# A change to a kernel

A Trainium2 kernel in Tile for eight cores. Each change is traced through the code before it is run; then its result is given, and at the end why.

## The inputs

From the reference program:

~~~python
kernel_name = 'mk_macaron_d1_jaxref_r8_b5c540'
~~~

The reference program's inputs, by name, type and shape, before any split over the cores:

~~~text
L0_attn_hidden_states: bfloat16 [2, 1024, 128]
L0_attn_in_proj_w: bfloat16 [128, 512]
L0_attn_conv_w: bfloat16 [256, 4]
L0_attn_conv_b: bfloat16 [256]
L0_attn_x_proj_w: bfloat16 [256, 96]
L0_attn_dt_proj_w: bfloat16 [64, 256]
L0_attn_dt_bias: bfloat16 [256]
L0_attn_A_log: bfloat16 [256, 16]
L0_attn_D_param: bfloat16 [256]
L0_attn_out_proj_w: bfloat16 [256, 128]
L0_ffn_Wg: bfloat16 [128, 8]
L0_ffn_bg: bfloat16 [8]
L0_ffn_W1: bfloat16 [8, 128, 512]
L0_ffn_b1: bfloat16 [8, 512]
L0_ffn_W2: bfloat16 [8, 512, 128]
L0_ffn_b2: bfloat16 [8, 128]
L0_ffn_gamma: bfloat16 [128]
L0_ffn_beta: bfloat16 [128]
~~~

## The kernel

This version passes the check below. Lines that stand in the diff are not repeated here, as marked.

~~~python
import concourse.bass as bass
from concourse import mybir
AF = mybir.ActivationFunctionType
OP = mybir.AluOpType
AX = mybir.AxisListType
BF = mybir.dt.bfloat16
F32 = mybir.dt.float32
T = 256
E, C, DFF = 8, 4, 512
DI, DN, DTR = 256, 16, 64
GRP = [list(range(8))]
def input_shard_spec():
    return {}
def kernel(tc, ins, outs):
    nc = tc.nc
    out = outs[0]
    i = {k.replace("L0_attn_", "a_").replace("L0_ffn_", "f_"): v for k, v in ins.items()}
    pid = nc.partition_id()
    with (
        tc.sbuf_pool(name="sb", bufs=1) as sb,
        tc.sbuf_pool(name="wk", bufs=2) as wk,
        tc.sbuf_pool(name="hb", bufs=4) as hbp,
        tc.psum_pool(name="pa", bufs=2) as pa,
        tc.psum_pool(name="pb", bufs=3) as pb,
        tc.psum_pool(name="pc", bufs=1) as pc,
    ):
        V, S, G, P = nc.vector, nc.scalar, nc.gpsimd, nc.tensor
        def bc(ap, shape):
            return ap.to_broadcast(shape)
        alog = sb.tile([128, 2, DN], BF, name="alog")
        S.dma_start(out=alog[:], in_=i["a_A_log"][:, :].rearrange("(t p) n -> p t n", p=128))
        xs = sb.tile([128, 2, 128], BF, name="xs")
        xh = sb.tile([3, 128], BF, name="xh")
        xall = i["a_hidden_states"][:, :, :].flatten_outer_dims()
        nc.sync.dma_start(out=xs[:], in_=xall[bass.ds(pid * T, T), :].rearrange("(p b) d -> p b d", b=2))
        w1 = sb.tile([128, E, DFF], BF, name="w1")
        w1b = sb.tile([128, E, DFF], BF, name="w1b")
        w1p = sb.tile([128, E, DFF], BF, name="w1p")
        w2 = sb.tile([128, E, C, 128], BF, name="w2")
        wg_b = sb.tile([128, E], BF, name="wg_b")
        bg_b = sb.tile([128, E], BF, name="bg_b")
        def ld_w1(q, es):
            q.dma_start(out=w1[:, es, :], in_=i["f_W1"][es, :, :].rearrange("e d f -> d e f"))
        def ld_w1b(q, es):
            q.dma_start(out=w1b[:, es, :], in_=i["f_W1"][es, 127, :].partition_broadcast(128))
        def ld_w2(q, es):
# ... lines 47 to 65 stand in the diff
        eps = sb.tile([128, 1], F32, name="eps")
        V.memset(eps[:], 1e-5)
        ones = sb.tile([128, 512], BF, name="ones")
        V.memset(ones[:], 1.0)
        m8 = sb.tile([128, 8], F32, name="m8")
        V.memset(m8[:], 1.0)
        V.memset(m8[:, 0:1], 0.0)
        V.memset(m8[:, 4:5], 0.0)
        xt1 = sb.tile([128, 2, 128], BF, name="xt1")
        V.memset(xt1[96:128], 1.0)
        xth = sb.tile([128, 4], BF, name="xth")
        V.memset(xth[96:128], 1.0)
        xt2 = sb.tile([128, 2, 128], BF, name="xt2")
        V.memset(xt2[96:128], 1.0)
        own = sb.tile([128, 1], F32, name="own")
        V.tensor_copy(own[:], m8[:, bass.ds(pid, 1)])
        wrm = pb.tile([128, 512], F32, name="wrm", tag="b")
        for k in range(10):
            P.matmul(wrm[:], lhsT=ones[:, 0:128], rhs=ones[:], start=True, stop=True)
        vec_b = sb.tile([128, 3, 2], BF, name="vec_b")
        gb_b = sb.tile([128, 2, 128], BF, name="gb_b")
        b2_b = sb.tile([E, 128], BF, name="b2_b")
        G.dma_start(out=gb_b[:, 0, :], in_=i["f_gamma"][:].partition_broadcast(128))
        G.dma_start(out=gb_b[:, 1, :], in_=i["f_beta"][:].partition_broadcast(128))
        G.dma_start(out=b2_b[:], in_=i["f_b2"][:, :])
        for k, nm in enumerate(("a_conv_b", "a_dt_bias", "a_D_param")):
            G.dma_start(out=vec_b[:, k, :], in_=i[nm][:].rearrange("(t p) -> p t", p=128))
        xw = sb.tile([128, 2, DTR + 2 * DN], BF, name="xw")
        nc.sync.dma_start(out=xw[:], in_=i["a_x_proj_w"][:, :].rearrange("(t p) n -> p t n", p=128))
        dtw = sb.tile([DTR, DI], BF, name="dtw")
        nc.sync.dma_start(out=dtw[:], in_=i["a_dt_proj_w"][:, :])
        inw = sb.tile([128, 2 * DI], BF, name="inw")
        nc.sync.dma_start(out=inw[:], in_=i["a_in_proj_w"][:, :])
        cw_b = sb.tile([128, DI, 4], BF, name="cw_b")
        nc.sync.dma_start(out=cw_b[:], in_=i["a_conv_w"][:, :].partition_broadcast(128))
        ow = sb.tile([128, 2, 128], BF, name="ow")
        nc.sync.dma_start(out=ow[:], in_=i["a_out_proj_w"][:, :].rearrange("(t p) n -> p t n", p=128))
        aexp = sb.tile([128, 2, DN], F32, name="aexp")
        dum = sb.tile([128, 1], F32, name="dum")
        def preload(func, dep):
            S.activation(dum[0:dep.shape[0]], dep, func, scale=0.0)
        preload(AF.Exp, eps[:])
        S.activation(aexp[:], alog[:], AF.Exp)
        preload(AF.Sqrt, aexp[:, 0, 0:1])
        def stats(srcs, n, np_, tag, after=None, late=False):
            st = wk.tile([128, n, 6], F32, name="st" + tag, tag="st" + tag)
            mv = wk.tile([128, n, 2], F32, name="mv" + tag, tag="mv" + tag)
            for s in range(n):
                V.bn_stats(st[0:np_, s, :], srcs[s])
            for s in range(n):
                V.bn_aggr(mv[0:np_, s, :], st[0:np_, s, :])
            sd = wk.tile([128, n], F32, name="sd" + tag, tag="sd" + tag)
            rs = wk.tile([128, n], F32, name="rs" + tag, tag="rs" + tag)
            S.activation(sd[0:np_], mv[0:np_, :, 1], AF.Sqrt, bias=eps[0:np_, 0:1])
            def recip():
                V.reciprocal(rs[0:np_], sd[0:np_])
            if after:
                preload(after, sd[0:np_, 0:1])
            if late:
                return mv, rs, recip
            recip()
            return mv, rs
        def ln_res(dst, src, n, np_, tag, res, tmp):
            mv, rs, recip = stats([src[:, s, :] for s in range(n)], n, np_, tag, late=True)
            for s in range(n):
                V.scalar_tensor_tensor(tmp[:, s, :], src[:, s, :], mv[0:np_, s, 0:1], gam[0:np_, 0, :], op0=OP.subtract, op1=OP.mult)
            recip()
            for s in range(n):
                V.scalar_tensor_tensor(dst[:, s, :], tmp[:, s, :], rs[0:np_, s:s + 1], res[:, s, :], op0=OP.mult, op1=OP.add)
        def norm(dst, src, mv, rs, s, np_=128):
            return V.tensor_scalar(dst, src, mv[0:np_, s, 0:1], rs[0:np_, s:s + 1], op0=OP.subtract, op1=OP.mult)
        def gate(l, n):
            t = lambda nm, w: wk.tile([128, n, w], F32, name=nm, tag=nm)
            mx = t("mx", 8)
            for s in range(n):
                V.max(mx[:, s, :], l[:, s, :])
            lm = t("lm", E)
            V.tensor_tensor(lm[:], l[:], bc(mx[:, :, 0:1], [128, n, E]), op=OP.subtract)
            th = t("th", E)
            S.activation(th[:], lm[:], AF.Tanh, scale=0.5)
            mk = t("mk", E)
            V.tensor_tensor(mk[:], l[:], bc(mx[:, :, 1:2], [128, n, E]), op=OP.is_ge)
            den = t("den", E)
            V.tensor_scalar(den[:], th[:], -1.0, 1.0, op0=OP.mult, op1=OP.add)
            V.reciprocal(den[:], den[:])
            ex = t("ex", E)
            V.scalar_tensor_tensor(ex[:], th[:], 1.0, den[:], op0=OP.add, op1=OP.mult)
            em = t("em", E)
            V.tensor_tensor(em[:], mk[:], ex[:], op=OP.mult)
            s1, s2 = t("s1", 1), t("s2", 1)
            V.tensor_reduce(s1[:, :, 0], ex[:], axis=AX.X, op=OP.add)
            V.tensor_reduce(s2[:, :, 0], em[:], axis=AX.X, op=OP.add)
            V.scalar_tensor_tensor(s2[:], s1[:], 1e-8, s2[:], op0=OP.mult, op1=OP.add)
            V.reciprocal(s2[:], s2[:])
            cw = t("cw", E)
            V.tensor_tensor(cw[:], em[:], bc(s2[:], [128, n, E]), op=OP.mult)
            return cw
        def w1_expert(dst, e, rhs):
            for c in range(C):
# ... lines 165 to 264 stand in the diff
                P.transpose(ohp[:], ohs[:], idf[:])
                self.o = wk.tile([3, 128], F32, name="oho", tag="oho")
                V.tensor_copy(self.o[:], ohp[:])
        wgf = sb.tile([128, E], F32, name="wgf")
        bgf = sb.tile([128, E], F32, name="bgf")
# ... lines 270 to 293 stand in the diff
        xhres = sb.tile([3, 128], F32, name="xhres")
# ... lines 295 to 309 stand in the diff
            V.tensor_tensor(dst.rearrange("p n (a b) -> p n a b", b=2), bc(idb[:].rearrange("p (a b) -> p a b", b=2).unsqueeze(1), [128, n, 64, 2]),
                            bc(src2.unsqueeze(2), [128, n, 64, 2]), op=OP.mult)
        def prep(e):
            if e == 0:
                V.tensor_copy(idb[:], idf[:])
# ... lines 315 to 350 stand in the diff
        xmp = pb.tile([128, 3, 128], BF, name="xmp", tag="b")
        xT = sb.tile([128, 4 + T], BF, name="xT")
        n1 = wk.tile([128, 2, 128], F32, name="n1", tag="n1")
        nh = wk.tile([3, 2, 128], F32, name="nh", tag="nh")
        xmh = sb.tile([3, 128], BF, name="xmh")
        ln_res(nh[:, 1:2, :], halo.o[:].unsqueeze(1), 1, 3, "h", xhres[:].unsqueeze(1), nh[:, 0:1, :])
        ln_res(x1, acc1, 2, 128, "a", xres, n1)
        mvh, rsh = stats([nh[:, 1, :]], 1, 3, "h")
        norm(xmh[:], nh[:, 1, :], mvh, rsh, 0, 3)
        mv, rs = stats([x1[:, s, :] for s in range(2)], 2, 128, "a", after=AF.Silu)
        for s in range(2):
            norm(xm[:, s, :], x1[:, s, :], mv, rs, s)
            P.transpose(xmp[:, s, :], xm[:, s, :], idb[:])
        P.transpose(xmp[:, 2, 0:3], xmh[:], idb[0:3, 0:3])
        xTs = xT[:, 4:4 + T].rearrange("p (t s) -> p s t", s=2)
        V.tensor_scalar(xT[:, 1:4], xmp[:, 2, 0:3], own[:, 0:1], None, op0=OP.mult)
        xc = V.tensor_copy(xTs, xmp[:, 0:2, :])
        with tc.issue_after(xc.ins):
            diag(diagA[:, 1], DN, aneg2[:, 1])
        zp = pb.tile([128, 2, T], F32, name="zp", tag="b")
        for t in range(2):
            P.matmul(zp[:, t, :], lhsT=inw[:, DI + t * 128:DI + (t + 1) * 128], rhs=xT[:, 4:4 + T], start=True, stop=True)
        sz = sb.tile([128, 2, T], BF, name="sz")
        S.activation(sz[:], zp[:], AF.Silu)
        up = [pb.tile([128, T], F32, name=f"up{t}", tag="b") for t in range(2)]
        u = sb.tile([128, 2, T], BF, name="u")
        for t in range(2):
            for k in (3, 2, 1, 0):
                P.matmul(up[t][:], lhsT=wk4[:, k, t * 128:(t + 1) * 128], rhs=xT[:, 1 + k:1 + k + T], start=(k == 3), stop=(k == 0))
            S.activation(u[:, t, :], up[t][:], AF.Silu, bias=vec[:, 0, t:t + 1])
        preload(AF.Softplus, u[:, 1, T - 1:T])
        dt = sb.tile([128, 2, T], BF, name="dt")
        for t in range(2):
            dtp = pb.tile([128, T], F32, name="dtp", tag="b")
            for k in range(2):
                P.matmul(dtp[:], lhsT=wdt[:, k, t * 128:(t + 1) * 128], rhs=u[:, k, :], start=(k == 0), stop=(k == 1))
            S.activation(dt[:, t, :], dtp[:], AF.Softplus, bias=vec[:, 1, t:t + 1])
        preload(AF.Exp, dt[:, 1, T - 1:T])
        dtu = sb.tile([128, 2, T], BF, name="dtu")
        dtuT = sb.tile([128, 2, 2, 128], BF, name="dtuT")
        cum = sb.tile([128, 2, T], BF, name="cum")
        hs = sb.tile([128, 2, DN, T], BF, name="hs")
        hc = sb.tile([128, 2, DN, T], BF, name="hc")
        ec = sb.tile([128, 2, 4, 4, T], BF, name="ec")
        crep = sb.tile([128, T], BF, name="crep")
# ... lines 396 to 402 stand in the diff
            for t in range(2):
                P.matmul(btp[:, b, :], lhsT=u[:, t, b * 128:(b + 1) * 128], rhs=xw[:, t, DTR:DTR + DN], start=(t == 0), stop=(t == 1))
        V.tensor_copy(bT[:], bc(btp[:].unsqueeze(3), [128, 2, DN, 2]))
        for b in range(2):
            diag(dB[:, b, 0:8], 8, bT[:, b, 0:8])
            G.tensor_tensor(dB[:, b, 8:16], bc(idb[:].unsqueeze(1), [128, 8, 128]), bc(bT[:, b, 8:16, 0:1], [128, 8, 128]), op=OP.mult)
        bcp = pb.tile([128, T], F32, name="bcp", tag="b")
# ... lines 410 to 416 stand in the diff
        def exp_dA(t, g):
            for h in range(2):
                n0 = 4 * g + 2 * h
                ap = pb.tile([128, 2, T], F32, name="ap", tag="b")
                for k in range(2):
                    P.matmul(ap[:, k, :], lhsT=diagA[:, t, n0 + k, :], rhs=dt[:, t, :], start=True, stop=True)
                S.activation(dA[:, t, n0:n0 + 2, 1:T], ap[:, :, 1:T], AF.Exp)
        db = {}
        ns = lambda g: slice(4 * g, 4 * g + 4)
        def mm_db(t, g):
            db[t, g] = pa.tile([128, 4, T], F32, name="db", tag="a")
            for h in range(2):
                for b in range(2):
                    P.matmul(db[t, g][:, 2 * h:2 * h + 2, b * 128:(b + 1) * 128], lhsT=dtuT[:, t, b, :],
                             rhs=dB[:, b, 4 * g + 2 * h:4 * g + 2 * h + 2, :], start=True, stop=True)
        def scan(t, g):
            fl = lambda a: a.rearrange("p n t -> p (n t)")
            V.tensor_tensor_scan(fl(hs[:, t, ns(g), :]), fl(dA[:, t, ns(g), :]), fl(db[t, g][:]), 0.0, op0=OP.mult, op1=OP.add)
        def ec_(eng, t, c):
            eng.tensor_tensor(ec[:, t, c], ec[:, t, c], bc(crep[:].unsqueeze(1), [128, 4, T]), op=OP.mult)
        def hc_(eng, t, g):
            eng.tensor_tensor(hc[:, t, ns(g), :], hs[:, t, ns(g), :], bcast[:, ns(g), :], op=OP.mult)
        def cum_(t):
            V.tensor_tensor_scan(cum[:, t, :], ones[:, 0:T], dt[:, t, :], 0.0, op0=OP.mult, op1=OP.add)
# ... lines 441 to 450 stand in the diff
                ep = pb.tile([128, 2, T], F32, name="ep", tag="b")
                q = 2 * (c // 2) + b
# ... lines 453 to 464 stand in the diff
                dup = pc.tile([128, 2, 128], BF, name="dup", tag="c")
                for b in range(2):
                    P.transpose(dup[:, b, :], dtu[:, t, b * 128:(b + 1) * 128], idb[:])
# ... lines 468 to 479 stand in the diff
                if j == 3:
                    V.tensor_copy(snd[:, 0, 0], hs[:, 0, :, T - 1])
                    S.activation(pz[:], pz[:], AF.Exp)
                    V.tensor_scalar(snd[:, 1], pz[:], own[:, 0:1], None, op0=OP.mult)
                if j == 6:
                    V.tensor_copy(snd[:, 0, 1, 0:12], hs[:, 1, 0:12, T - 1])
                if j + 2 < 8:
                    exp_dA(*seq[j + 2])
                exp_E(*seq[j])
                if j < 6:
                    ec_(G, *seq[j])
                if j in (1, 3, 5):
                    c_copy(j // 2)
                if j == 6:
                    c_copy(3)
                if j == 2:
                    hc_(G, 0, 0)
                if j + 2 < 8:
                    mm_db(*seq[j + 2])
            V.tensor_copy(snd[:, 0, 1, 12:16], hs[:, 1, 12:16, T - 1])
        preload(AF.Sqrt, ec[:, 1, 3, 3, T - 1:T])
        with tc.collective(replica_groups=GRP, shared_outs=[gat[:, 3:11, :]], sems=1) as cc:
# ... lines 502 to 509 stand in the diff
        for t, g in seq:
            if (t, g) != (0, 0):
                hc_(V, t, g)
            y_sum(t, g)
        ec_(V, 1, 2)
        ec_(V, 1, 3)
        rec = sb.tile([128, 3, 64], F32, name="rec")
        hin = sb.tile([128, 32], F32, name="hin")
        with tc.high_priority():
            V.tensor_copy(rec[:], gat[:, bass.ds(pid, 3), :])
            V.tensor_tensor(hin[:], rec[:, 0, 0:32], rec[:, 1, 32:64], op=OP.mult)
            V.tensor_tensor(hin[:], hin[:], rec[:, 1, 0:32], op=OP.add)
            V.tensor_tensor(hin[:], hin[:], rec[:, 2, 32:64], op=OP.mult)
            hib = sb.tile([128, 2, 8, DN], BF, name="hib")
            wide = lambda a: bc(a.rearrange("p (t n) -> p t n", t=2).unsqueeze(2), [128, 2, 8, DN])
            V.tensor_tensor(hib[:], wide(hin[:]), wide(rec[:, 2, 0:32]), op=OP.add)
            wp = pc.tile([128, 8, 4, 8], F32, name="wp", tag="c")
            for t in range(2):
                P.matmul(wp[:, 4 * t:4 * t + 4].rearrange("p q r k -> p (q r k)"), lhsT=hib[:, t].rearrange("p k n -> p (k n)"), rhs=idb[:], start=True, stop=True)
            V.tensor_tensor(w32[:].rearrange("p q (r x) -> p q r x", x=40)[:, :, :, 0:8], wp[:],
                            bc(m16o[:].unsqueeze(1).unsqueeze(1), [128, 8, 4, 8]), op=OP.mult)
        yg = sb.tile([128, 2, T], BF, name="yg")
        for t in range(2):
            for r in range(4):
                for q in range(4):
                    c, k = jmap[t, q, r]
                    P.matmul(yp[t][32 * q:32 * q + 32, :], lhsT=w32[:, 4 * t + q, 32 * r:32 * r + 32], rhs=ec[:, t, c, k, :],
                             start=False, stop=False, skip_group_check=True, tile_position=(0, 32 * q))
            P.matmul(yp[t], lhsT=idb[:], rhs=du[:, t, :], start=False, stop=True, skip_group_check=True)
            V.tensor_tensor(yg[:, t, :], yp[t], sz[:, t, :], op=OP.mult)
        op = pc.tile([128, 2, 128], F32, name="op", tag="c")
        for s in range(2):
            for t in range(2):
                P.matmul(op[:, s, :], lhsT=yg[:, t, s::2], rhs=ow[:, t, :], start=(t == 0), stop=(t == 1))
        x2 = sb.tile([128, 2, 128], F32, name="x2")
# ... lines 545 to 552 stand in the diff
        for s in range(2):
            norm(xn[:, s, :], x2[:, s, :], mv, rs, s)
            P.transpose(xtp[:, s, :], xn[:, s, :], idf[:])
        xr2 = sb.tile([128, 2, 128], F32, name="xr2")
        G.tensor_tensor(xr2[:], x2[:], bc(gam[:, 1, :].unsqueeze(1), [128, 2, 128]), op=OP.add)
        acc2 = sb.tile([128, 2, 128], F32, name="acc2")
        moe(xn, xtp, xt2, 2, acc2, 0)
        yo = sb.tile([128, 2, 128], BF, name="yo")
        n2 = wk.tile([128, 2, 128], F32, name="n2", tag="n1")
        ln_res(yo, acc2, 2, 128, "a", xr2, n2)
        fin = sb.tile([128, 8, 256], BF, name="fin")
        with tc.collective(replica_groups=GRP, shared_outs=[fin[:]], sems=1) as cc:
            (recv,) = cc.sems
            inc = cc.remote_dma_broadcast_einops(fin[:], yo[:].rearrange("p s d -> p (s d)"), remote_sem=recv, repeat="R p f -> S p R f")
            cc.wait_inc(recv, inc, acquire=[fin[:]])
        nc.sync.dma_start(out=out[:, :, :].rearrange("b (r p s) d -> p (b r) (s d)", r=4, s=2), in_=fin[:])
~~~

## The check

Each version is built for the chip and then run in the instruction-level simulator with its race detector on. The run must end, and the outputs must be finite and agree with the reference within bounds. A version can fail by a data race, a semaphore race, a deadlock, NaN or inf, wrong values, a read of memory that it has not written, or a refusal by the build. The simulator fills memory that was never written with NaN and refuses most reads of bytes that still belong to an earlier tile. Tile gives a tile its slot at its first write; tiles of one tag take their slots in the order in which the code first writes them, while other ready work may be reordered; a deadlock over slots is found when the kernel is built.

## Change 1, to the kernel above

~~~diff
--- before.py
+++ after.py
@@ -47,19 +47,18 @@
             q.dma_start(out=w2[:, es, :, :], in_=i["f_W2"][es, :, :].rearrange("e (p c) d -> p e c d", c=C))
         e0, e1 = slice(0, 1), slice(1, 2)
         ld_w1(S, e0)
+        nc.sync.dma_start(out=xh[:], in_=xall[bass.ds(((pid + 7) % 8) * T + (T - 3), 3), :])
         ld_w1b(nc.sync, e0)
+        nc.sync.dma_start(out=w1p[127:128, :, :], in_=i["f_b1"][:, :].unsqueeze(0))
         ld_w1(nc.sync, e1)
-        nc.sync.dma_start(out=w1p[127:128, :, :], in_=i["f_b1"][:, :].unsqueeze(0))
         ld_w1b(nc.sync, e1)
         G.dma_start(out=wg_b[:], in_=i["f_Wg"][:, :])
         G.dma_start(out=bg_b[:], in_=i["f_bg"][:].partition_broadcast(128))
-        nc.sync.dma_start(out=xh[:], in_=xall[bass.ds(((pid + 7) % 8) * T + (T - 3), 3), :])
-        ld_w2(nc.sync, slice(0, 2))
-        for g in range(1, 4):
-            es = slice(2 * g, 2 * g + 2)
-            ld_w1(nc.sync, es)
-            ld_w1b(nc.sync, es)
-            ld_w2(nc.sync, es)
+        for g in range(4):
+            if g < 3:
+                ld_w1(nc.sync, slice(2 * g + 2, 2 * g + 4))
+                ld_w1b(nc.sync, slice(2 * g + 2, 2 * g + 4))
+            ld_w2(nc.sync, slice(2 * g, 2 * g + 2))
         idf = sb.tile([128, 128], F32, name="idf")
         G.memset(idf[:], 0.0)
         G.affine_select(out=idf[:], in_=idf[:], compare_op=OP.not_equal, fill=1.0, base=0, pattern=[[-1, 128]], channel_multiplier=1)
@@ -165,100 +164,111 @@
                 P.matmul(dst(c), lhsT=w1p[:, e, c::C], rhs=rhs, start=True, stop=True)
         hps = {}
         def moe(xn, xtp, xt, n, acc, warm, prep=None, halo=None):
-            xc = V.tensor_copy(xt[0:127], xtp[0:127, 0:2, :])
+            V.tensor_copy(xt[0:127], xtp[0:127, 0:2, :])
             xtf = wk.tile([128, n, 128], F32, name="xtf", tag="xtf")
             S.activation(xtf[:, 0:2, :], xtp[:, 0:2, :], AF.Copy)
             if halo:
-                with tc.issue_after(xc.ins):
-                    xhp = halo.norm()
-                    V.tensor_copy(xth[0:127, 0:3], xhp[0:127, 0:3])
-                    V.tensor_copy(xtf[:, 2, :], xhp[:])
+                V.tensor_copy(xth[0:127, 0:3], halo.xt[0:127, 0:3])
+                V.tensor_copy(xtf[:, 2, :], halo.xt[:])
+                w1_sub(V, e1)
             rhs = xt[:].rearrange("p s t -> p (s t)")
             hp = {}
             def w1m(e):
-                hp[e] = pa.tile([128, C, T], F32, name="hp", tag="a")
-                w1_expert(lambda c: hp[e][:, c, :], e, rhs)
-            w1m(0)
-            lg = pc.tile([128, n, E], F32, name="lg", tag="c")
-            for s in range(n):
-                P.matmul(lg[:, s, :], lhsT=xtf[:, s, :], rhs=wgf[:], start=True, stop=True)
-            l = wk.tile([128, n, E], F32, name="l", tag="l")
-            V.tensor_tensor(l[:], lg[:], bc(bgf[:].unsqueeze(1), [128, n, E]), op=OP.add)
-            cw = gate(l, n)
-            ct = last = None
-            hs = {}
-            for e in range(E):
-                if e > 0:
-                    w1m(e)
+                if e < E:
+                    hp[e] = pa.tile([128, C, T], F32, name="hp", tag="a")
+                    w1_expert(lambda c: hp[e][:, c, :], e, rhs)
+            with tc.manual_schedule(engines={mybir.EngineType.PE}):
+                w1m(0)
+                lg = pc.tile([128, n, E], F32, name="lg", tag="c")
+                for s in range(n):
+                    P.matmul(lg[:, s, :], lhsT=xtf[:, s, :], rhs=wgf[:], start=True, stop=True)
+                w1m(1)
+                l = wk.tile([128, n, E], F32, name="l", tag="l")
+                V.tensor_tensor(l[:], lg[:], bc(bgf[:].unsqueeze(1), [128, n, E]), op=OP.add)
+                cw = gate(l, n)
+                ct = last = None
+                hs = {}
+                for e in range(E):
+                    hs[e] = hbp.tile([128, C, T], BF, name="h", tag="h")
+                    S.activation(hs[e][:], hp[e][:], AF.Gelu)
+                    w1m(e + 2)
+                    if halo and e == 6:
+                        halo.w1(1)
+                    yp = pb.tile([128, 2, 128], F32, name="yp", tag="b")
+                    for s in range(2):
+                        for c in range(C):
+                            P.matmul(yp[:, s, :], lhsT=hs[e][:, c, s * 128:(s + 1) * 128], rhs=w2[:, e, c, :], start=(c == 0), stop=(c == C - 1))
+                    for s in range(2):
+                        if e == 0:
+                            V.tensor_scalar(acc[:, s, :], yp[:, s, :], cw[:, s, e:e + 1], None, op0=OP.mult)
+                        else:
+                            last = V.scalar_tensor_tensor(acc[:, s, :], yp[:, s, :], cw[:, s, e:e + 1], acc[:, s, :], op0=OP.mult, op1=OP.add)
+                    if prep:
+                        if last is None:
+                            prep(e)
+                        else:
+                            with tc.issue_after(last.ins):
+                                prep(e)
+                    if e == 3:
+                        ctp = pc.tile([E, n, 128], F32, name="ctp", tag="c")
+                        for s in range(n):
+                            P.transpose(ctp[:, s, :], cw[:, s, :], idf[:])
+                        ct = wk.tile([E, n, 128], BF, name="ct", tag="ct")
+                        V.tensor_copy(ct[:], ctp[:])
+                    if e == 4:
+                        b2t = pc.tile([128, 2, 128], F32, name="b2t", tag="c")
+                        for s in range(2):
+                            P.matmul(b2t[:, s, :], lhsT=ct[:, s, :], rhs=b2_b[:], start=True, stop=True)
+                        V.tensor_tensor(acc[:], acc[:], b2t[:], op=OP.add)
+                        if halo:
+                            halo.cw(cw)
+                    if halo and e == 5:
+                        halo.w1(0)
+                    if halo and e == 6:
+                        halo.w2(0, ct)
+                fin = hs[E - 1]
                 if halo:
-                    halo.w1(e)
-                hs[e] = hbp.tile([128, C, T], BF, name="h", tag="h")
-                S.activation(hs[e][:], hp[e][:], AF.Gelu)
-                if halo and e % 4 == 3:
-                    halo.gelu(e // 4, cw)
-                yp = pb.tile([128, 2, 128], F32, name="yp", tag="b")
-                for s in range(2):
+                    halo.w2(1, ct)
+                    with tc.issue_after(halo.last.ins):
+                        preload(AF.Sqrt, fin[:, C - 1, T - 1:T])
+                    halo.out()
+                else:
+                    preload(AF.Sqrt, fin[:, C - 1, T - 1:T])
+                if warm:
+                    wrm = pc.tile([128, 512], F32, name="wrm", tag="c")
+                    for k in range(warm):
+                        P.matmul(wrm[:], lhsT=fin[:, 0, 0:128], rhs=ones[:], start=True, stop=True)
+        class Halo:
+            parts = (range(0, 6), range(6, 8))
+            def __init__(self, mv, rs):
+                norm(xnh[0:3], xh[:], mv, rs, 0, 3)
+                self.xt = pc.tile([128, 128], F32, name="xhp", tag="c")
+                P.transpose(self.xt[:], xnh[:], idf[:])
+                self.hw = {}
+            def cw(self, cw):
+                cd = wk.tile([3, E, 3], F32, name="cd", tag="cd")
+                V.tensor_tensor(cd[:], bc(cw[0:3, 2, :].unsqueeze(2), [3, E, 3]), bc(idf[0:3, 0:3].unsqueeze(1), [3, E, 3]), op=OP.mult)
+                cbp = pc.tile([128, E, 3], F32, name="cbp", tag="c")
+                P.matmul(cbp[:].rearrange("p e t -> p (e t)"), lhsT=onef[:], rhs=cd[:].rearrange("p e t -> p (e t)"), start=True, stop=True)
+                self.cb = wk.tile([128, E, 3], F32, name="cb", tag="cb")
+                V.tensor_copy(self.cb[:], cbp[:])
+            def w1(self, k):
+                es = self.parts[k]
+                hh = pc.tile([128, len(es), C, 3], F32, name="hh", tag="c")
+                for j, e in enumerate(es):
+                    w1_expert(lambda c: hh[:, j, c, :], e, xth[:, 0:3])
+                hg = wk.tile([128, len(es), C, 3], BF, name="hg", tag=f"hg{k}")
+                self.last = S.activation(hg[:], hh[:], AF.Gelu)
+                self.hw[k] = wk.tile([128, len(es), C, 3], BF, name="hw", tag=f"hw{k}")
+                V.tensor_tensor(self.hw[k][:], hg[:], bc(self.cb[:, es[0]:es[-1] + 1, :].unsqueeze(2), [128, len(es), C, 3]), op=OP.mult)
+            def w2(self, k, ct):
+                if k == 0:
+                    self.oh = pb.tile([128, 3], F32, name="oh", tag="b")
+                    P.matmul(self.oh[:], lhsT=b2_b[:], rhs=ct[:, 2, 0:3], start=True, stop=False)
+                for j, e in enumerate(self.parts[k]):
                     for c in range(C):
-                        P.matmul(yp[:, s, :], lhsT=hs[e][:, c, s * 128:(s + 1) * 128], rhs=w2[:, e, c, :], start=(c == 0), stop=(c == C - 1))
-                for s in range(2):
-                    if e == 0:
-                        V.tensor_scalar(acc[:, s, :], yp[:, s, :], cw[:, s, e:e + 1], None, op0=OP.mult)
-                    else:
-                        last = V.scalar_tensor_tensor(acc[:, s, :], yp[:, s, :], cw[:, s, e:e + 1], acc[:, s, :], op0=OP.mult, op1=OP.add)
-                if prep:
-                    if last is None:
-                        prep(e)
-                    else:
-                        with tc.issue_after(last.ins):
-                            prep(e)
-                if e == 2:
-                    ctp = pc.tile([E, n, 128], F32, name="ctp", tag="c")
-                    for s in range(n):
-                        P.transpose(ctp[:, s, :], cw[:, s, :], idf[:])
-                    ct = wk.tile([E, n, 128], BF, name="ct", tag="ct")
-                    V.tensor_copy(ct[:], ctp[:])
-                    b2t = pc.tile([128, 2, 128], F32, name="b2t", tag="c")
-                    for s in range(2):
-                        P.matmul(b2t[:, s, :], lhsT=ct[:, s, :], rhs=b2_b[:], start=True, stop=True)
-                    V.tensor_tensor(acc[:], acc[:], b2t[:], op=OP.add)
-            if halo:
-                halo.w2(ct)
-            preload(AF.Sqrt, hs[E - 1][:, C - 1, T - 1:T])
-            wrm = pc.tile([128, 512], F32, name="wrm", tag="c")
-            for k in range(warm):
-                P.matmul(wrm[:], lhsT=hs[E - 1][:, 0, 0:128], rhs=ones[:], start=True, stop=True)
-        class Halo:
-            def __init__(self):
-                self.hh = {}
-                self.hw = {}
-            def norm(self):
-                mvh, rsh = stats([xh[:]], 1, 3, "h", after=AF.Gelu)
-                norm(xnh[0:3], xh[:], mvh, rsh, 0, 3)
-                xhp = pc.tile([128, 128], F32, name="xhp", tag="c")
-                P.transpose(xhp[:], xnh[:], idf[:])
-                return xhp
-            def w1(self, e):
-                if e % 4 == 0:
-                    self.hh[e // 4] = pc.tile([128, 4, C, 3], F32, name="hh", tag="c")
-                w1_expert(lambda c: self.hh[e // 4][:, e % 4, c, :], e, xth[:, 0:3])
-            def gelu(self, k, cw):
-                hg = wk.tile([128, 4, C, 3], BF, name="hg", tag="hg")
-                S.activation(hg[:], self.hh[k][:], AF.Gelu)
-                if k == 0:
-                    cd = wk.tile([3, E, 3], F32, name="cd", tag="cd")
-                    V.tensor_tensor(cd[:], bc(cw[0:3, 2, :].unsqueeze(2), [3, E, 3]), bc(idf[0:3, 0:3].unsqueeze(1), [3, E, 3]), op=OP.mult)
-                    cbp = pc.tile([128, E, 3], F32, name="cbp", tag="c")
-                    P.matmul(cbp[:].rearrange("p e t -> p (e t)"), lhsT=onef[:], rhs=cd[:].rearrange("p e t -> p (e t)"), start=True, stop=True)
-                    self.cb = wk.tile([128, E, 3], F32, name="cb", tag="cb")
-                    V.tensor_copy(self.cb[:], cbp[:])
-                self.hw[k] = wk.tile([128, 4, C, 3], BF, name="hw", tag="hw")
-                V.tensor_tensor(self.hw[k][:], hg[:], bc(self.cb[:, 4 * k:4 * k + 4, :].unsqueeze(2), [128, 4, C, 3]), op=OP.mult)
-            def w2(self, ct):
-                self.oh = pc.tile([128, 3], F32, name="oh", tag="c")
-                P.matmul(self.oh[:], lhsT=b2_b[:], rhs=ct[:, 2, 0:3], start=True, stop=False)
-                for e in range(E):
-                    for c in range(C):
-                        P.matmul(self.oh[:], lhsT=w2[:, e, c, :], rhs=self.hw[e // 4][:, e % 4, c, :], start=False, stop=(e == E - 1 and c == C - 1))
+                        P.matmul(self.oh[:], lhsT=w2[:, e, c, :], rhs=self.hw[k][:, j, c, :], start=False, stop=(e == E - 1 and c == C - 1))
+            def out(self):
                 ohs = wk.tile([128, 3], F32, name="ohs", tag="ohs")
                 V.tensor_copy(ohs[:], self.oh[:])
                 ohp = pc.tile([3, 128], F32, name="ohp", tag="c")
@@ -270,24 +280,30 @@
         onef = sb.tile([3, 128], F32, name="onef")
         xnh = sb.tile([128, 128], F32, name="xnh")
         def w1_sub(eng, es):
-            eng.tensor_tensor(w1p[0:127, es], w1[0:127, es], w1b[0:127, es], op=OP.subtract)
+            return eng.tensor_tensor(w1p[0:127, es], w1[0:127, es], w1b[0:127, es], op=OP.subtract)
+        G.memset(xnh[:], 0.0)
+        gat = sb.tile([128, 11, 64], F32, name="gat")
+        G.memset(gat[:, 0:3, :], 0.0)
+        w32 = sb.tile([128, 8, 160], BF, name="w32")
+        G.memset(w32[:], 0.0)
+        dA = sb.tile([128, 2, DN, T], F32, name="dA")
+        G.memset(dA[:, :, :, 0:1], 0.0)
         mv, rs = stats([xs[:, 0, :], xs[:, 1, :]], 2, 128, "a")
+        mvh, rsh = stats([xh[:]], 1, 3, "h", after=AF.Gelu)
         xn = wk.tile([128, 2, 128], F32, name="xn", tag="xn")
         xtp = pb.tile([128, 2, 128], F32, name="xtp", tag="b")
         for s in range(2):
             nrm = norm(xn[:, s, :], xs[:, s, :], mv, rs, s)
             P.transpose(xtp[:, s, :], xn[:, s, :], idf[:])
         with tc.issue_after(nrm.ins):
+            halo = Halo(mvh, rsh)
             w1_sub(V, e0)
             V.tensor_copy(wgf[:], wg_b[:])
             V.tensor_copy(bgf[:], bg_b[:])
         V.memset(onef[:], 1.0)
-        G.memset(xnh[:], 0.0)
-        w1_sub(G, e1)
-        for e in range(2, E):
-            w1_sub(G, slice(e, e + 1))
+        for e in (2, 3, 4, 6):
+            wsub = w1_sub(G, slice(e, e + 1))
         idb = sb.tile([128, 128], BF, name="idb")
-        id32 = sb.tile([128, 32], BF, name="id32")
         m16 = sb.tile([128, 8], F32, name="m16")
         gam = sb.tile([128, 2, 128], F32, name="gam")
         xres = sb.tile([128, 2, 128], F32, name="xres")
@@ -295,15 +311,13 @@
         vec = sb.tile([128, 3, 2], F32, name="vec")
         aneg = sb.tile([128, 2, DN], F32, name="aneg")
         diagA = sb.tile([128, 2, DN, 128], BF, name="diagA")
-        selA = sb.tile([128, 2, 4, 8, DN], BF, name="selA")
+        selA = w1[:].rearrange("p e f -> p (e f)").rearrange("p (t j n) -> p t j n", t=2, n=DN)
+        dB = w1b[:].rearrange("p e f -> p (e f)").rearrange("p (b n j) -> p b n j", b=2, n=DN)
         xb4 = sb.tile([128, 2, 4, 32], BF, name="xb4")
         xc8 = sb.tile([128, 2, 8, DN], BF, name="xc8")
         wk4 = sb.tile([128, 4, DI], BF, name="wk4")
         xwT = sb.tile([DTR, 2, 128], BF, name="xwT")
         wdt = sb.tile([128, 2, DI], BF, name="wdt")
-        dA = sb.tile([128, 2, DN, T], F32, name="dA")
-        gat = sb.tile([128, 11, 64], F32, name="gat")
-        w32 = sb.tile([128, 8, 160], BF, name="w32")
         m16o = sb.tile([128, 8], F32, name="m16o")
         aneg2 = sb.tile([128, 2, DN, 2], BF, name="aneg2")
         def diag(dst, n, src2):
@@ -315,36 +329,34 @@
                 V.tensor_scalar(gam[:], gb_b[:], 0.5, None, op0=OP.mult)
                 V.tensor_scalar(aneg[:], aexp[:], -1.0, None, op0=OP.mult)
                 V.tensor_copy(aneg2[:], bc(aneg[:].unsqueeze(3), [128, 2, DN, 2]))
-                G.tensor_tensor(wk4[:], bc(inw[:, 0:DI].unsqueeze(1), [128, 4, DI]), cw_b[:].rearrange("p c k -> p k c"), op=OP.mult)
-                G.tensor_tensor(xhres[:], xh[:], gam[0:3, 1, :], op=OP.add)
-                G.tensor_tensor(xres[:], xs[:], bc(gam[:, 1, :].unsqueeze(1), [128, 2, 128]), op=OP.add)
+                with tc.issue_after(wsub.ins):
+                    G.tensor_tensor(xhres[:], xh[:], gam[0:3, 1, :], op=OP.add)
+                    G.tensor_tensor(xres[:], xs[:], bc(gam[:, 1, :].unsqueeze(1), [128, 2, 128]), op=OP.add)
+                    G.tensor_tensor(wk4[:], bc(inw[:, 0:DI].unsqueeze(1), [128, 4, DI]), cw_b[:].rearrange("p c k -> p k c"), op=OP.mult)
+                    G.tensor_copy(xb4[:], bc(xw[:, :, DTR:].unsqueeze(2), [128, 2, 4, 32]))
+                    G.tensor_copy(xc8[:], bc(xw[:, :, DTR + DN:].unsqueeze(2), [128, 2, 8, DN]))
             if e == 1:
-                V.tensor_reduce(id32[:], idf[:].rearrange("p (q c) -> p c q", q=4), axis=AX.X, op=OP.max)
+                w1_sub(V, slice(5, 6))
                 V.tensor_copy(vec[:], vec_b[:])
             if e == 2:
-                diag(diagA[:, 0], DN, aneg2[:, 0])
                 xwp = pc.tile([DTR, 2, 128], BF, name="xwp", tag="c")
                 for t in range(2):
                     P.transpose(xwp[:, t, :], xw[:, t, 0:DTR], idb[:])
                 S.activation(xwT[:], xwp[:], AF.Copy)
+                w1_sub(V, slice(7, 8))
             if e == 3:
+                for t in range(2):
+                    G.tensor_tensor(selA[:, t], bc(idb[:].unsqueeze(2), [128, 128, DN]), bc(aneg2[:, t, :, 0].unsqueeze(1), [128, 128, DN]), op=OP.mult)
                 V.tensor_reduce(m16[:], idf[:].rearrange("p (k n) -> p k n", n=16), axis=AX.X, op=OP.max)
                 V.tensor_scalar(m16o[:], m16[:], own[:, 0:1], None, op0=OP.mult)
-                G.memset(dA[:, :, :, 0:1], 0.0)
-                G.memset(gat[:, 0:3, :], 0.0)
-                G.memset(w32[:], 0.0)
-                G.tensor_copy(xb4[:], bc(xw[:, :, DTR:].unsqueeze(2), [128, 2, 4, 32]))
-                G.tensor_copy(xc8[:], bc(xw[:, :, DTR + DN:].unsqueeze(2), [128, 2, 8, DN]))
-                for t in range(2):
-                    G.tensor_tensor(selA[:, t].rearrange("p r k n -> p (r k) n"), bc(id32[:].unsqueeze(2), [128, 32, DN]),
-                                    bc(aneg[:, t, :].unsqueeze(1), [128, 32, DN]), op=OP.mult)
+            if e == 4:
+                diag(diagA[:, 0], DN, aneg2[:, 0])
             if e == 5:
                 wdp = pc.tile([128, 2, DI], F32, name="wdp", tag="c")
                 for t in range(2):
                     P.matmul(wdp[:, t, :], lhsT=xwT[:, t, :], rhs=dtw[:], start=True, stop=True)
                 S.activation(wdt[:], wdp[:], AF.Copy)
         acc1 = sb.tile([128, 2, 128], F32, name="acc1")
-        halo = Halo()
         moe(xn, xtp, xt1, 3, acc1, 14, prep, halo)
         x1 = sb.tile([128, 2, 128], F32, name="x1")
         xm = sb.tile([128, 2, 128], BF, name="xm")
@@ -396,7 +408,6 @@
         du = sb.tile([128, 2, T], BF, name="du")
         bcast = sb.tile([128, DN, T], BF, name="bcast")
         bT = sb.tile([128, 2, DN, 2], BF, name="bT")
-        dB = sb.tile([128, 2, DN, 128], BF, name="dB")
         jmap = {}
         btp = pc.tile([128, 2, DN], F32, name="btp", tag="c")
         for b in range(2):
@@ -410,7 +421,6 @@
         for t in range(2):
             P.matmul(bcp[:], lhsT=xb4[:, t].rearrange("p a b -> p (a b)"), rhs=u[:, t, :], start=(t == 0), stop=(t == 1))
         bcr = sb.tile([128, T], BF, name="bcr")
-        V.tensor_copy(bcr[:], bcp[:])
         crp = pb.tile([128, T], F32, name="crp", tag="b")
         for t in range(2):
             P.matmul(crp[:], lhsT=xc8[:, t].rearrange("p a b -> p (a b)"), rhs=u[:, t, :], start=(t == 0), stop=(t == 1))
@@ -441,10 +451,9 @@
         def c_copy(g):
             for h in range(2):
                 bp = pb.tile([128, 2, T], F32, name="bp", tag="b")
-                row = 32 * ((2 * g + h) % 4)
                 for k in range(2):
                     n = DN + 4 * g + 2 * h + k
-                    P.matmul(bp[:, k, :], lhsT=bc(id32[row:row + 32, n:n + 1], [32, 128]), rhs=bcr[row:row + 32, :], start=True, stop=True)
+                    P.matmul(bp[:, k, :], lhsT=bc(idb[:, n:n + 1], [128, 128]), rhs=bcr[:], start=True, stop=True)
                 S.activation(bcast[:, 4 * g + 2 * h:4 * g + 2 * h + 2, :], bp[:], AF.Copy)
         def exp_E(t, c):
             for b in range(2):
@@ -453,12 +462,15 @@
                 for k in range(2):
                     r = 2 * (c % 2) + k
                     jmap[t, q, r] = (c, 2 * b + k)
-                    P.matmul(ep[:, k, :], lhsT=selA[32 * q:32 * q + 32, t, r].rearrange("p k n -> p (k n)"), rhs=cum[32 * q:32 * q + 32, t, :], start=True, stop=True)
+                    P.matmul(ep[:, k, :], lhsT=selA[:, t, 32 * q + 8 * r:32 * q + 8 * r + 8].rearrange("p k n -> p (k n)"), rhs=cum[:, t, :], start=True, stop=True)
                 S.activation(ec[:, t, c, 2 * b:2 * b + 2], ep[:], AF.Exp)
         seq = [(t, g) for t in range(2) for g in range(4)]
         snd = sb.tile([128, 2, 2, DN], F32, name="snd")
         pz = sb.tile([128, 2, DN], F32, name="pz")
         with tc.manual_schedule(engines={mybir.EngineType.PE, mybir.EngineType.Activation, mybir.EngineType.DVE, mybir.EngineType.Pool}):
+            wrm = pc.tile([128, 512], F32, name="wrm", tag="c")
+            for k in range(6):
+                P.matmul(wrm[:], lhsT=u[:, 1, 0:128], rhs=ones[:], start=True, stop=True)
             exp_dA(0, 0)
             for t in range(2):
                 V.tensor_tensor(dtu[:, t, :], dt[:, t, :], u[:, t, :], op=OP.mult)
@@ -468,12 +480,13 @@
                 V.tensor_copy(dtuT[:, t], dup[:])
             mm_db(0, 0)
             exp_dA(0, 1)
-            V.tensor_copy(crep[:], crp[:])
-            cum_(0)
             mm_db(0, 1)
             for j in range(8):
                 scan(*seq[j])
                 if j == 0:
+                    cum_(0)
+                    V.tensor_copy(crep[:], crp[:])
+                    V.tensor_copy(bcr[:], bcp[:])
                     cum_(1)
                     G.tensor_tensor(du[:], u[:], bc(vec[:, 2, :].unsqueeze(2), [128, 2, T]), op=OP.mult)
                     G.tensor_tensor(pz[:], aneg[:], bc(cum[:, :, T - 1:T], [128, 2, DN]), op=OP.mult)
@@ -502,8 +515,7 @@
             (recv,) = cc.sems
             inc = cc.remote_dma_broadcast_einops(gat[:, 3:11, :], snd[:].rearrange("p a t n -> p (a t n)"), remote_sem=recv, repeat="R p f -> S p R f")
             cc.wait_inc(recv, inc, acquire=[gat[:, 3:11, :]])
-        yps = pa.tile([128, 2, 512], F32, name="yps", tag="a")
-        yp = [yps[:, t, 0:T] for t in range(2)]
+        yp = [pa.tile([128, T], F32, name=f"yps{t}", tag="a")[:] for t in range(2)]
         def y_sum(t, g):
             for k in range(4):
                 P.matmul(yp[t], lhsT=idb[:], rhs=hc[:, t, 4 * g + k, :], start=(4 * g + k == 0), stop=False, skip_group_check=True)
@@ -545,8 +557,7 @@
         wrm = pb.tile([128, 512], F32, name="wrm", tag="b")
         for k in range(7):
             P.matmul(wrm[:], lhsT=yg[:, 1, 0:128], rhs=ones[:], start=True, stop=True)
-        for s in range(2):
-            V.tensor_tensor(x2[:, s, :], x1[:, s, :], op[:, s, :], op=OP.add)
+        V.tensor_tensor(x2[:], x1[:], op[:], op=OP.add)
         mv, rs = stats([x2[:, s, :] for s in range(2)], 2, 128, "a", after=AF.Gelu)
         xn = wk.tile([128, 2, 128], F32, name="xn", tag="xn")
         xtp = pb.tile([128, 2, 128], F32, name="xtp2", tag="b")
~~~

### Trace

**1. Hunks in order.**
- Loads: `xh` moves earlier; `w1`, `w1b`, `w2` loads are interleaved differently.
- `moe`: PE under `manual_schedule`; `w1m` runs two experts ahead in pool `pa`; `ctp`, `b2t` and the halo tiles move in `pc`.
- `Halo`: transposed in `__init__`; parts of 6 and 2 experts; `oh` moves to `pb`.
- Setup: `gat`, `w32`, `dA` memsets move earlier; `w1_sub` is split over V and G; `id32` goes.
- `selA` and `dB` become views of `w1` and `w1b`.
- `prep`: work is moved among experts.
- Scan: `bcr`, `crep`, `cum_(0)` move after the first scan; `c_copy` and `exp_E` use 128 rows; a 6-matmul `wrm` appears in `pc`.
- `yps` becomes two `pa` tiles; `x2` becomes one add.

**2. Loads.** Expert 0 is loaded by `S` and sync, expert 1 by sync. The loop gives g=0: `w1[2:4]`, `w2[0:2]`; g=1: `w1[4:6]`, `w2[2:4]`; g=2: `w1[6:8]`, `w2[4:6]`; g=3: `w2[6:8]` only. All eight experts are covered, and `w1p[127:128]` is still written. Coverage is complete.

**3. Who writes `w1p`, and before which read?** Expert 0: `w1_sub(V, e0)`. Expert 1: `w1_sub(V, e1)` under `if halo`, before `w1m(0)`. Experts 2, 3, 4, 6: the G loop. Expert 5: `prep(1)`; expert 7: `prep(2)`. Dependencies follow code order, so the writer must come first. `w1m(5)` is called at e=3 and `w1m(7)` at e=5, both after their prep. `w1m(2)`, called at e=0, follows the G loop. The second `moe` writes none and needs none, since `w1p` is not aliased.

**4. Aliases.** Does `selA` overwrite `w1` while a subtraction still needs it? `selA` has 2*128*16 = 4096 elements, as does `w1` with 8*512. It is first written in `prep(3)`; the last reader of `w1` in code is `w1_sub(V, slice(7, 8))` in `prep(2)`. Since `selA` is sliced from `w1[:]`, the accesses are recorded on `w1`, and the write waits for those reads. `dB` is 2*16*128 = 4096 and is first written after `btp`, later still. The second `moe` reads neither `w1` nor `w1b`. No lost data.

**5. `pa` slots in `moe`.** Each `hp` is 4*256*4 = 4096 B, two banks, two slots. Trip 0: `hp[0]`, `hp[1]` hold both; Gelu of `hp[0]` comes before `w1m(2)`. Trip 3: Gelu of `hp[3]` frees a slot for `hp[5]`. Trip 7: `w1m(9)` does nothing because of `if e < E`. PE in code order waits only on Gelu of an expert whose matmuls precede, so no circle forms. `hs` has four slots, each read by its own trip's `yp`.

**6. The single `pc` slot.** Order of first writes in the first `moe`: `xhp`, `lg`, `xwp` (e=2), `ctp` (e=3), `b2t`, `cbp` (e=4), `wdp`, `hh` of part 0 (e=5), `hh` of part 1 (e=6), `ohp`, `wrm`. Each needs the former's readers:
- `xhp` is read by the `xth` and `xtf` copies; `lg` needs `xtf[:, 2, :]` from that very copy, so the order suits.
- `lg` is read by the add into `l`; `xwp` by the Copy into `xwT`; `ctp` by the copy into `ct`.
- `b2t` needs `ct`, and is read by the add into `acc`, which waits for `yp(4)`, already earlier on PE.
- `cbp` is read into `cb`; `wdp` into `wdt`; `hh` by Gelu into `hg`.
- `ohp` needs `oh` finished, and `wrm` follows the copy into `self.o`.

No reader depends on a later PE instruction.

**7. Halo indices.** `parts` are 0–5 and 6–7. `hw[0]` uses `cb[:, 0:6]`, `hw[1]` uses `cb[:, 6:8]`, and broadcasting gives [128, 6, 4, 3] and [128, 2, 4, 3]. `halo.cw` at e=4 precedes `w1(0)` at e=5. `oh` starts with the `b2_b` matmul at e=6, is extended for experts 0–5, then for 6–7 after the loop with stop at e=7, c=3. Does `yp(7)` clear its written bits meanwhile? It is another `pb` tile, another bank; the Trainium skill's PSUM page confines the clearing to the output's bank. `halo.last` is the Gelu of part 1, the last assignment, so the `Sqrt` preload edge is on Activation and points backwards.

**8. Halo inputs.** `G.memset(xnh[:], 0.0)` now precedes `norm(xnh[0:3], ...)` in code, and the transpose reads all 128 rows afterwards. `mvh, rsh` are made before `Halo(mvh, rsh)`. `xth` row 127 keeps its 1.0, as the copy covers 0:127. `self.o` is assigned in `out()` and is the name read by `halo.o`. Every byte that is read has a writer.

**9. `prep` edges.** `wsub` is bound by the G loop to expert 6, and `w1_sub` now returns the instruction, so `wsub.ins` exists. The edges hold Pool instructions behind that subtraction, which needs only DMAs. `last` is None at e=0, so `prep(0)` runs without the other edge. `idb` is written at `prep(0)`, before `xwp` and `selA`; `diagA[:, 0]` at e=4 precedes `exp_dA`.

**10. `exp_E` and `c_copy`.** `selA[p, t, j, n]` is identity[p, j] times `aneg2`. Columns 32q+8r to +8 give, for q=0, r=0, rows 0–7; for q=3, r=3, 120–127. The old form chose row 32q + (8r+k), the same row; the other rows contribute zero. `aneg2` is bf16, but the old product was rounded to bf16 too. For `c_copy`, n is 16 to 31; `idb[:, n]` picks `bcr` row n, replica 0 of `xb4`, where the old code picked the same column from another replica. The values agree.

**11. Late release of `bcp` and `crp`.** Both hold `pb` slots until after `scan(0)`, leaving one of three. Can `ap` starve? `exp_dA(0, 0)` writes one `ap`, Exp reads it, the next reuses the slot; likewise for `exp_dA(0, 1)`. Nothing there needs `bcr` or `crep`. `scan(0)` needs `dA` group 0 and `db[0, 0]`, both reachable; then DVE copies `crep` and `bcr`, ahead of the `ec_` at j=0 and `c_copy(0)` at j=1. `cum_(0)` precedes `exp_E(0, 0)`. `wrm` takes `pc` after `btp` is copied, and `dup` follows. Slow, but it moves.

**12. `yps` and `x2`.** Two tiles of 1 KiB take both `pa` slots once the scans have released `db`. Each is separately started by `4 * g + k == 0`, and the tiled matmuls accumulate on all partitions written by that group. The next `hp` waits for the `yg` multiplications, which precede it. `x2` adds one SBUF and one PSUM operand, legal on DVE.

**13. Leftovers.** `id32` has no remaining use. The early memsets of `gat[:, 0:3]`, `w32` and `dA[..., 0:1]` still precede their readers, and remote writes go to `gat[:, 3:11]`. SBUF demand falls with `dB`, `selA` and `id32` removed.

**14. Weighing.** No fault was followed to a failure. The riskiest new access is the `selA` write into `w1`, closed by `w1_sub(V, slice(7, 8))` standing in `prep(2)`; next is the `pb` squeeze, closed by `V.tensor_copy(bcr[:], bcp[:])` before the next `exp_dA`. What remains uncertain is how the builder treats a PE-only manual block. The forecast is a pass.

Verdict before the run: it passes the check (chance of passing: 82 in 100).

### Result

The version passed the check.

## Why change 1 passed

A near version read memory that it had not written, or went out of bounds:

~~~text
concourse.bass_interp.WorkerFailure: Worker process crashed during simulation: 1 (exit code 1), 2 (exit code 1), 3 (exit code 1), 4 (exit code 1), 5 (exit code 1), 6 (exit code 1), 7 (exit code 1), 8 (exit code 1)
Worker 1 raised RuntimeError: Attempt to read data for sbuf tensor w1p_126 (id: 11) accessed memory that's partially uninitialized
(The other workers' errors are in this exception's `raised`, and on stderr.)
~~~

From that version to this one:

~~~diff
--- before.py
+++ after.py
@@ -171,4 +171,5 @@
                 V.tensor_copy(xth[0:127, 0:3], halo.xt[0:127, 0:3])
                 V.tensor_copy(xtf[:, 2, :], halo.xt[:])
+                w1_sub(V, e1)
             rhs = xt[:].rearrange("p s t -> p (s t)")
             hp = {}
@@ -325,5 +326,4 @@
         def prep(e):
             if e == 0:
-                w1_sub(V, e1)
                 V.tensor_copy(idb[:], idf[:])
                 V.tensor_scalar(gam[:], gb_b[:], 0.5, None, op0=OP.mult)
@@ -336,6 +336,4 @@
                     G.tensor_copy(xb4[:], bc(xw[:, :, DTR:].unsqueeze(2), [128, 2, 4, 32]))
                     G.tensor_copy(xc8[:], bc(xw[:, :, DTR + DN:].unsqueeze(2), [128, 2, 8, DN]))
-                    for t in range(2):
-                        G.tensor_tensor(selA[:, t], bc(idb[:].unsqueeze(2), [128, 128, DN]), bc(aneg2[:, t, :, 0].unsqueeze(1), [128, 128, DN]), op=OP.mult)
             if e == 1:
                 w1_sub(V, slice(5, 6))
@@ -348,4 +346,6 @@
                 w1_sub(V, slice(7, 8))
             if e == 3:
+                for t in range(2):
+                    G.tensor_tensor(selA[:, t], bc(idb[:].unsqueeze(2), [128, 128, DN]), bc(aneg2[:, t, :, 0].unsqueeze(1), [128, 128, DN]), op=OP.mult)
                 V.tensor_reduce(m16[:], idf[:].rearrange("p (k n) -> p k n", n=16), axis=AX.X, op=OP.max)
                 V.tensor_scalar(m16o[:], m16[:], own[:, 0:1], None, op0=OP.mult)
~~~

The change calls `w1m(1)` before the expert loop, so expert 1's slice of `w1p` is read earlier in code order than before. Its rows 0:127 come only from `w1_sub(V, e1)`. In this version that call stands under `if halo:`, after the `xtf[:, 2, :]` copy and ahead of both `w1m(0)` and `w1m(1)`, so the matmuls' reads come after a recorded write.

In the near version the call stood in `prep(0)`, which the loop reaches at e=0, after `w1m(1)`. The matmul then read `w1p[:, 1, c::C]` when only row 127 had been loaded by DMA. The message names exactly that tensor, `w1p_126`, as "partially uninitialized". The rule, a refused read of unwritten bytes, comes from the check and the message; that dependencies follow the order of the code comes from the kernel's framework.

The near version also put the `selA` multiplication in `prep(0)`. `selA` is a view of `w1`, and `prep(1)` and `prep(2)` still subtract `w1` for experts 5 and 7. There the later subtractions would have read `selA`'s values; likely wrong weights, not run, since the first fault ended the simulation. Here the write stands in `prep(3)`, after `w1_sub(V, slice(7, 8))`.

On a chip. No chip run of this version is shown, and a pass in the simulator leaves that open.

The trace in hindsight. The forecast was right. Step 3 decided it: it placed `w1_sub(V, e1)` before `w1m(0)`, the line whose displacement broke the near version. Step 4 placed the `selA` write after expert 7's subtraction.

Step 6 holds: its order of first writes in `pc` is the order of the code. At e=5 `prep(5)` writes `wdp` first and `halo.w1(0)` follows; part 1's `halo.w1(1)` at e=6 precedes `yp(6)`, which the list leaves unstated.

Step 10 is inexact in one phrase, "from another replica": the old `row = 32 * ((2 * g + h) % 4)` is 0 where 2g+h is 0 or 4, so two of the eight cases already read replica 0. Its conclusion that the values agree stands.

The result settles the doubt about the PE-only manual block: it built and ran.

To carry over. When a change issues matmuls for a later expert ahead of the loop, check that the instruction preparing that expert's weights stands before the early call in code order, and that a buffer reused as a view is written only after its last old reader.
